# A change to a kernel

A Trainium2 kernel in raw Bass. Each change is traced through the code before it is run; then its result is given, and at the end why.

## The inputs

The reference program's inputs, by name, type and shape:

~~~text
x: float32 [32, 256, 256]
ctx_1024: float32 [32, 256, 256]
mask_BxSxS2_fk0: float32 [32, 256, 256]
L0_xattn_Wq: float32 [256, 256]
L0_xattn_bq: float32 [256]
L0_xattn_Wk: float32 [256, 256]
L0_xattn_bk: float32 [256]
L0_xattn_Wv: float32 [256, 256]
L0_xattn_bv: float32 [256]
L0_xattn_Wo: float32 [256, 256]
L0_xattn_bo: float32 [256]
L0_xattn_Wg: float32 [256, 256]
L0_xattn_bg: float32 [256]
L0_xattn_W1: float32 [1024, 256]
L0_xattn_b1: float32 [1024]
L0_xattn_W2: float32 [256, 1024]
L0_xattn_b2: float32 [256]
L0_xattn_g1: float32 [256]
L0_xattn_be1: float32 [256]
L0_xattn_g2: float32 [256]
L0_xattn_be2: float32 [256]
L1_xattn_qkv_w: float32 [768, 256]
L1_xattn_sa_out_w: float32 [256, 256]
L1_xattn_sa_out_b: float32 [256]
L1_xattn_r_w1: float32 [128, 256]
L1_xattn_r_b1: float32 [128]
L1_xattn_r_w2: float32 [1, 128]
L1_xattn_r_b2: float32 [1]
L1_xattn_ca_in_w: float32 [768, 256]
L1_xattn_ca_in_b: float32 [768]
L1_xattn_ca_out_w: float32 [256, 256]
L1_xattn_ca_out_b: float32 [256]
L1_xattn_ff_w1: float32 [1024, 256]
L1_xattn_ff_b1: float32 [1024]
L1_xattn_ff_w2: float32 [256, 1024]
L1_xattn_ff_b2: float32 [256]
L1_xattn_n1_g: float32 [256]
L1_xattn_n1_b: float32 [256]
L1_xattn_n2_g: float32 [256]
L1_xattn_n2_b: float32 [256]
L1_xattn_n3_g: float32 [256]
L1_xattn_n3_b: float32 [256]
~~~

## The kernel

This version passes the check below. Parts that the changes do not touch are left out, as marked.

~~~python
from contextlib import ExitStack
import numpy as np
import concourse.bass as bass
from concourse import mybir
F32 = mybir.dt.float32
F32R = mybir.dt.float32r
BF16 = mybir.dt.bfloat16
FP16 = mybir.dt.float16
ACT = mybir.ActivationFunctionType
ALU = mybir.AluOpType
AX = mybir.AxisListType
P = 128
B, S, D = 32, 256, 256
H, HD = 16, 16
HH = H // 2
TT = S // P
KC = D // P
FF = 1024
NQ = FF // D
BLOCK = 64
NBLK = S // BLOCK
EPS = 1e-5
UNIT = KC * D
QSLOTS = (0, 1, 2, 0, 1, 0)
KSLOTS = (0, 0, 0, 1, 1, 2)
ROWS = len(QSLOTS) * HD
VC = 3 * HD + 1
BLOCKED = 1e30
FUTURE = 3e38
UNITS = (["q0", "k0", "v0", "o0", "g0"] + [f"up0_{i}" for i in range(NQ)] + [f"down0_{i}" for i in range(NQ)]
         + ["q1", "k1", "v1", "o1", "q2", "k2", "v2", "o2"]
         + [f"up1_{i}" for i in range(NQ)] + [f"down1_{i}" for i in range(NQ)])
U = {n: i for i, n in enumerate(UNITS)}
NORM_OF = {"q0": 0, "k0": 0, "v0": 0, "q1": 2, "k1": 2, "v1": 2, "q2": 3}
NORM_OF.update({f"up0_{i}": 1 for i in range(NQ)})
NORM_OF.update({f"up1_{i}": 4 for i in range(NQ)})
SCALE_OF = {"q0": -0.25, "q1": -0.0625, "q2": -0.25}
BIASED = [n for n in UNITS if n in NORM_OF] + ["k2", "v2"]
BCOL = {n: 2 * i for i, n in enumerate(BIASED)}
NBC = 2 * len(BIASED)
# ... lines 41 to 43 left out
NSMALL = RB2 + 1
USES = {
    0: [("tr0", 2), ("qk0", 2), ("v", 2), ("qk1", 2)],
    1: [("tro", 0), ("trc", 1), ("out", 0), ("tr1", 1)] + [(f"up{q}", 1) for q in range(NQ)]
       + [("down", 0), ("tr2", 1), ("qk0", 0), ("v", 1), ("qk1", 0)],
    2: [("tro", 2), ("out", 2), ("tr3", 2), ("v", 2), ("qk0", 2), ("qk1", 2)],
    3: [("tro", 0), ("out", 1), ("tr4", 0)] + [(f"up{q}", 0) for q in range(NQ)] + [("down", 1)],
}
NU = {k: len(v) for k, v in USES.items()}
IDX = {k: {n: i for i, (n, _) in enumerate(v)} for k, v in USES.items()}
BANK = {k: {n: b for n, b in v} for k, v in USES.items()}
TRS = {0: ["tr0"], 1: ["tro", "trc", "tr1", "tr2"], 2: ["tro", "tr3"], 3: ["tro", "tr4"]}
CHAIN = {1: 0, 3: 0, 0: 1, 2: 1}
RING = {(0, 0): 0, (0, 1): 1, (1, 0): 2, (1, 1): 0, (2, 0): 1, (2, 1): 2}
FFN_LAYER = {1: 0, 3: 1}
EXP_LAG, TURN_LAG, SPLIT_LAG, AV_LAG, OUT_LAG = 1, 2, 3, 5, 6
RING3 = 3
STAGES = RING3
GROUP = 4
NG = H // GROUP
HEADS = [(0, 0), (1, -1), (2, -2)]
TURN = len(HEADS) * H
PIECES = {
    0: [(-26, "mask"), (-22, "stats0"), (-21, "norm0"), (-20, "tr0"), (-18, "qk0"), (-16, "v"), (-14, "qk1")],
    1: [(22, "tro"), (22, "trc"), (23, "out"), (24, "stats1"), (25, "norm1"), (26, "tr1"), (27, "up0"),
        (28, "up1"), (29, "down0"), (31, "up2"), (33, "down1"), (35, "up3"), (37, "down2"), (40, "down3"),
        (40, "stats2"), (41, "norm2"), (42, "tr2"), (44, "qk0"), (46, "v"), (49, "qk1")],
    2: [(64, "carry_ctx"), (86, "tro"), (87, "out"), (90, "stats3"), (91, "norm3"), (93, "tr3"), (102, "v"),
        (105, "qk0"), (110, "qk1"), (126, "carry_x")],
    3: [(150, "tro"), (151, "out"), (152, "stats4"), (153, "norm4"), (154, "tr4"), (155, "up0"), (156, "up1"),
        (157, "down0"), (158, "up2"), (159, "down1"), (160, "up3"), (161, "down2"), (163, "down3")],
}
def in_turn(wanted):
    return [(w, -(at // TURN)) for at, w in sorted(wanted, key=lambda x: x[0] % TURN)]
def when(k, name):
    return next(at for at, n in PIECES[k] if n == name)
CHAINS = [in_turn([(when(k, first), k) for k, first in ends])
          for ends in ([(1, "tro"), (3, "tro")], [(0, "tr0"), (2, "tro")])]
BUILDS = in_turn([(when(k, "qk0"), k) for k in range(3)])
NORMS = in_turn([(when(k, f"norm{n}"), n) for n, k in enumerate([0, 1, 1, 2, 3])])
class Seq:
    def __init__(self, reg, off):
        self.reg, self.off = reg, off
    def __add__(self, n):
        return Seq(self.reg, self.off + n)
    def count(self, per, k):
        n = self.off * per + k
        return n if self.reg is None else self.reg * per + n
    def index(self):
        return self.off if self.reg is None else self.reg + self.off
def wait(eng, sem, value):
    if not isinstance(value, int) or value > 0:
        eng.wait_ge(sem, value)
def program(nc, x, ctx_in, mask, weights, small, rows, rw1, out):
    with ExitStack() as stack:
        def sb(name, shape, dt=F32):
            return stack.enter_context(nc.sbuf_tensor(name, shape, dt))
        def ps(name, shape):
            return stack.enter_context(nc.psum_tensor(name, shape, F32))
        made = {}
        def sem(name):
            if name not in made:
                made[name] = stack.enter_context(nc.semaphore(name))
            return made[name]
        WH = sb("WH", [P, len(UNITS) * UNIT], F32R)
        WL = sb("WL", [P, len(UNITS) * UNIT], F32R)
        QS = [sb(f"QS{r}", [ROWS, HH, S], BF16) for r in range(3)]
        KS = [sb(f"KS{r}", [ROWS, HH, S], BF16) for r in range(3)]
        X = [sb(f"X{n}", [P, TT, D]) for n in range(5)]
# ... lines 113 to 115 left out
        XH, XL = [[sb(f"X{w}{n}", [P, KC, S], F32R) for n in range(2)] for w in "HL"]
        CH, CL = [[sb(f"C{w}{n}", [P, KC, S], F32R) for n in range(2)] for w in "HL"]
        parts = [sb(f"parts{c}", [P, 3, 2, S], BF16) for c in range(2)]
        rest = sb("rest", [P, TT, D])
        V = [sb(f"V{a}", [P, TT, H, VC], BF16) for a in range(3)]
        PR = sb("PR", [P, RING3, TT, S])
        nmax = sb("nmax", [P, RING3, TT])
        PH = [sb(f"PH{n}", [P, KC, TT, P], FP16) for n in range(RING3)]
        PL = [sb(f"PL{n}", [P, KC, TT, P], FP16) for n in range(RING3)]
# ... lines 125 to 130 left out
        R = sb("R", [P, 5, D])
# ... lines 132 to 149 left out
        SC = [ps(f"SC{n}", [P, TT, S]) for n in range(2)]
        PT = [ps(f"PT{n}", [P, KC, TT, P]) for n in range(2)]
        AV = ps("AV", [P, TT * GROUP, VC])
        T = [ps(f"T{n}", [P, 2, S]) for n in range(3)]
        def wait_apart(eng, *waits):
            waits = [(m, v if isinstance(v, int) else eng.to_reg(v)) for m, v in waits]
            eng.wait_ge(sem("small_loaded"), 16)
            for m, v in waits:
                wait(eng, m, v)
        def w_in(W, unit, kc, lo=0, n=D):
            at = U[unit] * UNIT + kc * D + lo
            return W[:, at:at + n]
        x_v = x.rearrange("b (t p) d -> b p t d", p=P)
        c_v = ctx_in.rearrange("b (t p) d -> b p t d", p=P)
        m_v = mask.rearrange("b (t p) d -> b p t d", p=P)
        o_v = out.rearrange("b (t p) d -> b p t d", p=P)
        def exists(seq):
            return seq.reg is not None or 0 <= seq.off < B
        def back(order, what, seq):
            at = [w for w, _ in order].index(what)
            turn = seq + -order[at][1]
            for _ in range(4 * len(order)):
                at -= 1
                if at < 0:
                    at, turn = at + len(order), turn + -1
                if exists(turn + order[at][1]):
                    return order[at][0], turn + order[at][1]
            return None
        def stream(eng, loop, attn_step, piece, shift=0):
            def turn(i):
                prev = back(HEADS, 0, i) if exists(i + -3) else None
                work = [(at % TURN + shift, name, k, i + -(at // TURN)) for k in PIECES for at, name in PIECES[k]]
                if i.reg is None and i.off == 1:
                    work.append((5, "router", None, Seq(None, 0)))
                work.sort(key=lambda w: w[0])
                for n, (a, off) in enumerate(HEADS):
                    cur = (a, i + off) if exists(i + off) else None
                    for s in range(H):
                        attn_step(cur, prev, s)
                        for at, name, k, seq in work:
                            if at == H * n + s and exists(seq):
                                piece(name, k, seq)
                    prev = cur
            for n in range(-1, 3):
                turn(Seq(None, n))
            with loop(3, B - 1) as i:
                turn(Seq(i, 0))
            for n in range(B - 1, B + 3):
                turn(Seq(None, n))
        def head(cur, prev, s, lag):
            if s - lag >= 0:
                return None if cur is None else (*cur, s - lag)
            return None if prev is None else (*prev, H + s - lag)
        slot_of = {a: n for n, (a, _) in enumerate(HEADS)}
        def place(a, h):
            return (H * slot_of[a] + h) % RING3
        def before(a, seq, h, n):
            if h - n >= 0:
                return a, seq, h - n
            old = back(HEADS, a, seq)
            if old is None:
                return None
            at, turn = slot_of[a], seq + -dict(HEADS)[a]
            follows = HEADS[at - 1][0] == old[0] and (turn + (HEADS[at - 1][1] - (at == 0))).off == old[1].off
            return (*old, H + h - n) if follows else (*old, H - 1)
        def low_before(k, name, seq):
            names = {0: ["qk0", "v", "qk1"], 1: ["qk0", "v", "qk1"], 2: ["v", "qk0", "qk1"]}
            n = names[k].index(name) - 1
            if n < 0:
                old = back(BUILDS, k, seq)
                if old is None:
                    return sem("qk_low0"), 0
                (k, seq), n = old, 2
            name = names[k][n]
            if name == "v":
                return sem(f"v_low{k}"), seq.count(1, 1)
            return sem(f"qk_low{k}"), seq.count(2, int(name[2]) + 1)
        def reader_of_scores(a):
            return sem(f"exp_done{a}") if a == 2 else sem(f"min_done{a}")
        def bank_free(eng, k, name, seq):
            n, bank = IDX[k][name], BANK[k][name]
            earlier = [i for i in range(n) if USES[k][i][1] == bank]
            if earlier:
                wait(eng, sem(f"t{k}_freed"), seq.count(NU[k], earlier[-1] + 1))
            else:
                old = back(CHAINS[CHAIN[k]], k, seq)
                if old:
                    pk, pseq = old
                    last = max(i for i in range(NU[pk]) if USES[pk][i][1] == bank)
                    wait(eng, sem(f"t{pk}_freed"), pseq.count(NU[pk], last + 1))
        def mm_done(k, name, seq):
            return sem(f"t{k}_product"), seq.count(NU[k], IDX[k][name] + 1)
        def freed(k, name, seq):
            return sem(f"t{k}_freed"), seq.count(NU[k], IDX[k][name] + 1)
        def tr_high(k, name, seq):
            return sem(f"t{k}_tr_high"), seq.count(len(TRS[k]), TRS[k].index(name) + 1)
        X_OF_NORM = {0: 0, 1: 1, 2: 2, 3: 3, 4: 4}
        TR_OF_NORM = {0: (0, "tr0"), 1: (1, "tr1"), 2: (1, "tr2"), 3: (2, "tr3"), 4: (3, "tr4")}
        def x_ready(eng, n, seq):
            if n == 0:
                wait(eng, sem("x_loaded"), seq.count(16, 16))
            else:
                k, name = {1: (1, "out"), 2: (1, "down"), 3: (2, "out"), 4: (3, "out")}[n]
                wait(eng, *freed(k, name, seq))
        units = list(UNITS)
        block = stack.enter_context(nc.Block())
        @block.sync
        def _(sp):
            def sp_wait(semaphore, value):
                wait_apart(sp, (semaphore, value))
# ... lines 260 to 268 left out
            def load_x(seq):
                sp_wait(*freed(1, "out", seq + -1))
                sp.dma_start(X[0][:, :, :], x_v[seq.index()]).then_inc(sem("x_loaded"), 16)
            def load_mask(seq):
                sp_wait(sem("min_done0"), seq.count(H, 0))
                sp.dma_start(mask_add[0][:, :, :], m_v[seq.index()]).then_inc(sem("mask_loaded"), 16)
            def load_ctx(seq):
                sp_wait(*mm_done(1, "trc", seq + -1))
                sp.dma_start(ctx_tok[:, :, :], c_v[seq.index()]).then_inc(sem("ctx_loaded"), 16)
            def stacks(a, c, seq):
                sp_wait(sem(f"qk_low{a}"), seq.count(2, c + 1))
                at = 2 * [w for w, _ in HEADS].index(a) + c
                turn = seq + -dict(HEADS)[a]
                for n in (at - 3, at - 6, at - 9):
                    old, off = HEADS[n % 6 // 2]
                    user = turn + (n // 6 + off)
                    if exists(user):
                        sp_wait(sem(f"scores_done{old}"), user.count(H, H if n % 2 else HH))
                        break
# ... lines 288 to 292 left out
            PLAN = {
# ... lines 294 to 302 left out
            def step(a, s, i):
                for what, *args, off in PLAN.get((a, s), []):
                    seq = i + off
                    if not exists(seq):
                        continue
                    if what == "stack":
                        stacks(*args, seq)
                    elif what == "store":
                        sp_wait(*freed(3, "down", seq))
                        sp.dma_start(o_v[seq.index()], X[4][:, :, :]).then_inc(sem("stored"), 16)
                    else:
                        {"mask": load_mask, "ctx": load_ctx, "x": load_x}[what](seq)
            def turn(i):
                for a, _ in HEADS:
                    for s in range(H):
                        step(a, s, i)
            for n in range(-1, 3):
                turn(Seq(None, n))
            with sp.Fori(3, B - 1) as i:
                turn(Seq(i, 0))
            for n in range(B - 1, B + 3):
                turn(Seq(None, n))
            sp.wait_ge(sem("stored"), 16 * B)
        @block.gpsimd
        def _(pool):
            pool.memset(ident[:, :], 0.0).then_inc(sem("pool_zeroed"), 1)
            pool.memset(mask_add[1][:, :, :], 0.0).then_inc(sem("pool_zeroed"), 1)
            pool.memset(mhalf[:, :], -0.5).then_inc(sem("pool_zeroed"), 1)
            for a in range(3):
                pool.memset(V[a][:, :, :, 3 * HD:VC], 1.0).then_inc(sem("ones_set"), 1)
            pool.wait_ge(sem("pool_zeroed"), 3)
            pool.affine_select(out=ident[:, :], in_=ident[:, :], compare_op=ALU.not_equal, fill=1.0, base=0,
                               pattern=[[-1, P]], channel_multiplier=1).then_inc(sem("ident_ready"), 1)
            for t in range(TT):
                pool.affine_select(out=mask_add[1][:, t, :], in_=mask_add[1][:, t, :], compare_op=ALU.is_ge,
                                   fill=FUTURE, base=P * t, pattern=[[-1, S]],
                                   channel_multiplier=1).then_inc(sem("causal_ready"), 1)
            def attn_step(cur, prev, s):
                pass
            def piece(name, k, seq):
                if name == "mask":
                    wait_apart(pool, (sem("mask_loaded"), seq.count(16, 16)))
                    pool.tensor_scalar(mask_add[0][:, :, :], mask_add[0][:, :, :], 1.0, -1e9, ALU.subtract,
                                       ALU.mult).then_inc(sem("mask_made"), 1)
                elif name == "carry_ctx":
                    wait_apart(pool, freed(1, "trc", seq), mm_done(2, "qk1", seq + -1))
                    pool.tensor_copy(CH[1][:, :, :], CH[0][:, :, :])
                    pool.tensor_copy(CL[1][:, :, :], CL[0][:, :, :]).then_inc(sem("ctx_carried"), 1)
                elif name == "carry_x":
                    wait(pool, sem("ln3_xhat"), seq.count(1, 1))
                    wait(pool, sem("stored"), seq.count(16, 0))
                    row = R[:, 3, :].unsqueeze(1).to_broadcast([P, TT, D])
                    pool.tensor_tensor(X[4][:, :, :], X[3][:, :, :], row, ALU.add).then_inc(sem("x_biased3"), 1)
                elif name.startswith("stats"):
                    n = int(name[5])
                    wait_apart(pool, (sem(f"ln{n}_moments"), seq.count(1, 1)))
                    pool.tensor_scalar_add(veps[:, :], mv[:, :, 1], EPS).then_inc(sem(f"ln{n}_veps"), 1)
                    wait(pool, sem(f"ln{n}_veps"), seq.count(1, 1))
                    pool.tensor_tensor(rstd[:, :], veps[:, :], mhalf[:, :], ALU.pow).then_inc(sem(f"ln{n}_rstd"), 1)
                elif name.startswith("norm"):
                    n = int(name[4])
                    if n == 3:
                        return
                    xn = X[X_OF_NORM[n]]
                    wait(pool, sem(f"ln{n}_xhat"), seq.count(1, 1))
                    row = R[:, n, :].unsqueeze(1).to_broadcast([P, TT, D])
                    pool.tensor_tensor(xn[:, :, :], xn[:, :, :], row, ALU.add).then_inc(sem(f"x_biased{n}"), 1)
                elif name in ("qk0", "qk1"):
                    c = int(name[2])
                    wait_apart(pool, freed(k, name, seq))
                    pool.tensor_copy(parts[c][:, 1, :, :], rest[:, :, :]).then_inc(sem(f"qk_mid{k}"), 1)
                    wait(pool, sem(f"qk_mid{k}"), seq.count(2, c + 1))
                    pool.tensor_tensor(parts[c][:, 2, :, :], rest[:, :, :], parts[c][:, 1, :, :],
                                       ALU.subtract).then_inc(sem(f"qk_low{k}"), 1)
                elif name == "v":
                    wait_apart(pool, freed(k, name, seq))
                    pool.tensor_copy(V[k][:, :, :, HD:2 * HD],
                                     rest[:, :, :].rearrange("p t (h f) -> p t h f", f=HD)).then_inc(sem(f"v_mid{k}"), 1)
                    wait(pool, sem(f"v_mid{k}"), seq.count(1, 1))
                    pool.tensor_tensor(V[k][:, :, :, 2 * HD:3 * HD], rest[:, :, :].rearrange("p t (h f) -> p t h f", f=HD),
                                       V[k][:, :, :, HD:2 * HD], ALU.subtract).then_inc(sem(f"v_low{k}"), 1)
                elif name in ("up0", "up1", "up2", "up3"):
                    q = int(name[2])
                    wait(pool, sem(f"h_high{k}"), seq.count(NQ, q + 1))
                    pool.tensor_tensor(hl[q % 2][:, :, :], hf[:, :, :], hh[q % 2][:, :, :],
                                       ALU.subtract).then_inc(sem(f"h_low{k}"), 1)
            stream(pool, pool.Fori, attn_step, piece)
        @block.scalar
        def _(act):
            def attn_step(cur, prev, s):
                at = head(cur, prev, s, SPLIT_LAG)
                if at:
                    a, seq, h = at
                    wait(act, sem(f"turned{a}"), seq.count(H, h + 1))
                    old = before(a, seq, h, RING3)
                    if old:
                        wait(act, sem(f"av_done{old[0]}"), old[1].count(H, old[2] + 1))
                    if a == 1:
                        act.activation(PH[place(a, h)][:, 0, :, :], PT[h % 2][:, 0, :, :], ACT.Copy)
                        act.activation(PH[place(a, h)][:, 1, 1, :], PT[h % 2][:, 1, 1, :], ACT.Copy).then_inc(
                            sem(f"p_high{a}"), 1)
                    else:
                        act.activation(PH[place(a, h)][:, :, :, :], PT[h % 2][:, :, :, :], ACT.Copy).then_inc(
                            sem(f"p_high{a}"), 1)
                at = head(cur, prev, s, EXP_LAG)
                if at:
                    a, seq, h = at
                    wait(act, sem(f"min_done{a}"), seq.count(H, h + 1))
                    if a == 2:
                        old = before(a, seq, h, RING3)
                        if old:
                            wait(act, sem(f"turned{old[0]}"), old[1].count(H, old[2] + 1))
                    for qt in range(TT):
                        n = P if a == 1 and qt == 0 else S
                        src = SC[h % 2][:, qt, 0:n] if a == 2 else PR[:, place(a, h), qt, 0:n]
                        ins = act.activation(PR[:, place(a, h), qt, 0:n], src, ACT.Exp,
                                             bias=nmax[:, place(a, h), qt:qt + 1], scale=-1.0)
                    ins.then_inc(sem(f"exp_done{a}"), 1)
            def piece(name, k, seq):
                if name.startswith("tr"):
                    wait(act, *mm_done(k, name, seq))
                    dst = CH[0] if name == "trc" else XH[CHAIN[k]]
                    if name == "trc":
                        wait(act, sem("ctx_carried"), seq.count(1, 0))
                    act.activation(dst[:, :, :], T[BANK[k][name]][:, :, :], ACT.Copy).then_inc(sem(f"t{k}_tr_high"), 1)
                elif name in ("qk0", "qk1"):
                    c = int(name[2])
                    wait(act, *mm_done(k, name, seq))
                    old = back(BUILDS, k, seq)
                    if old:
                        wait(act, sem(f"stack{old[0]}_{c}"), old[1].count(192, 192))
                    for side, w in enumerate("qk"):
                        b = BCOL[f"{w}{k}"] + c
                        ins = act.activation(parts[c][:, 0, side, :], T[BANK[k][name]][:, side, :], ACT.Identity,
                                             bias=bcol[:, b:b + 1])
                    ins.then_inc(sem(f"qk_high{k}"), 1)
                elif name == "v":
                    wait(act, *mm_done(k, name, seq))
                    wait(act, sem(f"av_done{k}"), seq.count(H, 0))
                    act.activation(V[k][:, :, :, 0:HD],
                                   T[BANK[k][name]][:, :, :].rearrange("p t (h f) -> p t h f", f=HD),
                                   ACT.Copy).then_inc(sem(f"v_high{k}"), 1)
                elif name in ("up0", "up1", "up2", "up3"):
                    q = int(name[2])
                    wait(act, *mm_done(k, name, seq))
                    if q:
                        wait(act, sem(f"h_low{k}"), seq.count(NQ, q))
                    else:
                        old = back(CHAINS[0], k, seq)
                        if old:
                            wait(act, sem(f"h_low{old[0]}"), old[1].count(NQ, NQ))
                    for j in range(KC):
                        b = BCOL[f"up{FFN_LAYER[k]}_{q}"] + j
                        ins = act.activation(hf[:, j, :], T[BANK[k][name]][:, j, :], ACT.Relu,
                                             bias=bcol[:, b:b + 1])
                    ins.then_inc(sem(f"t{k}_freed"), 1)
                    if q >= 2:
                        wait(act, sem(f"down_part{k}"), seq.count(2, q - 1))
                    wait(act, *freed(k, name, seq))
                    act.activation(hh[q % 2][:, :, :], hf[:, :, :], ACT.Copy).then_inc(sem(f"h_high{k}"), 1)
                elif name == "router":
                    act.wait_ge(sem("router_hidden"), 1)
                    act.activation(rhid[:, :], T[1][:, 0, 0:NBLK], ACT.Relu,
                                   bias=smalls[:, RB1:RB1 + 1]).then_inc(sem("router_relu"), 1)
            stream(act, act.Fori, attn_step, piece)
        @block.vector
        def _(dve):
            dve.wait_ge(sem("small_loaded"), 16)
            dve.wait_ge(sem("rows_loaded"), 16)
            dve.wait_ge(sem("bg_loaded"), 16)
            dve.tensor_tensor(R[:, 0, :], R[:, 0, :], xhat[:, 1, :], ALU.add).then_inc(sem("row0_summed"), 1)
            for n, u in enumerate(units):
                dve.wait_ge(sem(f"w_loaded{n % STAGES}"), 16 * (n // STAGES + 1))
                st, full = stage[:, n % STAGES, :, :], wfull[n % 2]
                if n >= 2:
                    dve.wait_ge(sem("w_split"), n - 1)
                for kc in range(KC):
                    g = GAIN0 + 2 * NORM_OF[u] + kc if u in NORM_OF else None
                    scale = SCALE_OF.get(u, 1.0)
                    if g is None:
                        ins = dve.tensor_copy(full[:, kc, :], st[:, kc, :])
                    else:
# ... lines 485 to 515 left out
                if u[0] == "o":
                    a = int(u[1])
                    r = (0, 2, 3)[a]
                    dve.wait_ge(sem("row_product"), a + 1)
                    if a == 0:
                        dve.wait_ge(sem("row0_summed"), 1)
                    dve.tensor_tensor(R[:, r, :], T[1][:, 0, :], R[:, r, :], ALU.add).then_inc(sem("row_ready"), 1)
                dve.wait_ge(sem("w_high"), n + 1)
                dve.tensor_tensor(WL[:, at], flat, WH[:, at], ALU.subtract).then_inc(sem("w_split"), 1)
            dve.wait_ge(sem("w_split"), len(units))
            dve.wait_ge(sem("row_ready"), 3)
            dve.wait_ge(sem("bias_scaled"), 3)
            dve.wait_ge(sem("bias_col"), len(BIASED))
            dve.tensor_copy(keep[:, 0:1], smalls[:, 0:1]).then_inc(sem("start_done"), 1)
            def attn_step(cur, prev, s):
                at = head(cur, prev, s, 0)
                if at:
                    a, seq, h = at
                    scores = (sem(f"scores_done{a}"), seq.count(H, h + 1))
                    if a == 2:
                        wait(dve, *scores)
                        dve.tensor_reduce(nmax[:, place(a, h), :], SC[h % 2][:, :, :], axis=AX.X,
                                          op=ALU.min).then_inc(sem("min_done2"), 1)
                    else:
                        waits = [scores]
                        old = before(a, seq, h, RING3)
                        if old:
                            waits.append((sem(f"turned{old[0]}"), old[1].count(H, old[2] + 1)))
                        if h == 0:
                            waits.append((sem("mask_made"), seq.count(1, 1)) if a == 0 else
                                         (sem("sparse_ready"), TT))
                        wait_apart(dve, *waits)
                        for qt in range(TT):
                            n = P if a == 1 and qt == 0 else S
                            ins = dve.tensor_tensor_reduce(
                                out=PR[:, place(a, h), qt, 0:n], in0=SC[h % 2][:, qt, 0:n],
                                in1=mask_add[a][:, qt, 0:n], scale=1.0, scalar=3.4e38, op0=ALU.add, op1=ALU.min,
                                accum_out=nmax[:, place(a, h), qt:qt + 1])
                        ins.then_inc(sem(f"min_done{a}"), 1)
                out = head(cur, prev, s, OUT_LAG)
                if out and out[2] % GROUP == GROUP - 1:
                    a, seq, h = out
                    wait(dve, sem(f"av_done{a}"), seq.count(H, h + 1))
                    old = before(a, seq, h, GROUP)
                    if old:
                        wait(dve, sem(f"o_ready{old[0]}"), old[1].count(NG, old[2] // GROUP + 1))
                    dve.reciprocal(orec[:, :], AV[:, :, 3 * HD])
                    dve.tensor_reduce(osum[:, :, :], AV[:, :, 0:3 * HD].rearrange("p g (r f) -> p g f r", r=3),
                                      axis=AX.X, op=ALU.add).then_inc(sem(f"o_sum{a}"), 1)
                at = head(cur, prev, s, SPLIT_LAG)
                if at:
                    a, seq, h = at
                    wait(dve, sem(f"p_high{a}"), seq.count(H, h + 1))
                    low, turned, high = PL[place(a, h)], PT[h % 2], PH[place(a, h)]
                    if a == 1:
                        dve.tensor_tensor(low[:, 0, :, :], turned[:, 0, :, :], high[:, 0, :, :], ALU.subtract)
                        dve.tensor_tensor(low[:, 1, 1, :], turned[:, 1, 1, :], high[:, 1, 1, :],
                                          ALU.subtract).then_inc(sem("p_low1"), 1)
                    else:
                        dve.tensor_tensor(low[:, :, :, :], turned[:, :, :, :], high[:, :, :, :],
                                          ALU.subtract).then_inc(sem(f"p_low{a}"), 1)
                if out and out[2] % GROUP == GROUP - 1:
                    a, seq, h = out
                    g = h // GROUP
                    wait(dve, sem(f"o_sum{a}"), seq.count(NG, g + 1))
                    if g == 0:
                        old = back(HEADS, a, seq)
                        if old:
                            wait(dve, *mm_done(old[0] + 1, "tro", old[1]))
                    dve.tensor_tensor(
                        o_tok[:, :, g * GROUP * HD:(g + 1) * GROUP * HD].rearrange("p t (h f) -> p t h f", f=HD),
                        osum[:, :, :].rearrange("p (t h) f -> p t h f", h=GROUP),
                        orec[:, :].rearrange("p (t h) -> p t h", h=GROUP).unsqueeze(3).to_broadcast([P, TT, GROUP, HD]),
                        ALU.mult).then_inc(sem(f"o_ready{a}"), 1)
            def piece(name, k, seq):
                if name.startswith("stats"):
                    n = int(name[5])
# ... lines 593 to 612 left out
                elif name.startswith("tr"):
                    wait(dve, *tr_high(k, name, seq))
                    high, low = (CH[0], CL[0]) if name == "trc" else (XH[CHAIN[k]], XL[CHAIN[k]])
                    dve.tensor_tensor(low[:, :, :], T[BANK[k][name]][:, :, :], high[:, :, :],
                                      ALU.subtract).then_inc(sem(f"t{k}_freed"), 1)
                elif name in ("qk0", "qk1"):
# ... lines 619 to 671 left out
                        for half in range(2):
                            at = slice(half * BLOCK, (half + 1) * BLOCK)
                            n = 2 * t + half
                            ins = dve.tensor_copy(keep_q[at, t:t + 1], keep[at, n:n + 1])
                    ins.then_inc(sem("keep_steps"), 1)
                    dve.wait_ge(sem("keep_steps"), 2)
                    for t in range(TT):
                        dve.tensor_scalar(rest[:, t, :], keep_k[:, 0, :], keep_q[:, t:t + 1], -BLOCKED, ALU.mult,
                                          ALU.mult).then_inc(sem("keep_steps"), 1)
                        dve.wait_ge(sem("keep_steps"), 3 + 2 * t)
                        dve.tensor_scalar_add(rest[:, t, :], rest[:, t, :], BLOCKED).then_inc(sem("keep_steps"), 1)
                        dve.wait_ge(sem("keep_steps"), 4 + 2 * t)
                        dve.tensor_tensor(mask_add[1][:, t, :], mask_add[1][:, t, :], rest[:, t, :],
                                          ALU.max).then_inc(sem("sparse_ready"), 1)
            stream(dve, dve.Fori, attn_step, piece)
        @block.tensor
        def _(pe):
            pe.wait_ge(sem("small_loaded"), 16)
            for n, u in enumerate(units):
                if u in NORM_OF:
                    pe.wait_ge(sem(f"w_loaded{n % STAGES}"), 16 * (n // STAGES + 1))
                    if n:
                        pe.wait_ge(sem("bias_col"), len([v for v in units[:n] if v in BCOL]))
                    s0 = SHIFT0 + 2 * NORM_OF[u]
                    for oc in range(KC):
                        for kc in range(KC):
                            ins = pe.matmul(T[0][:, 0, BCOL[u] + oc:BCOL[u] + oc + 1],
                                            stage[:, n % STAGES, kc, oc * P:(oc + 1) * P], smalls[:, s0 + kc:s0 + kc + 1],
                                            start=(kc == 0), stop=(kc == KC - 1))
# ... lines 701 to 713 left out
            def three(out, stat, move, first, last, lone=True):
                (sh, sl), (mh, ml) = stat, move
                pe.matmul(out, sh, mh, start=first, stop=False, skip_group_check=not lone)
                pe.matmul(out, sh, ml, start=False, stop=False, skip_group_check=not lone)
                return pe.matmul(out, sl, mh, start=False, stop=last, skip_group_check=not lone)
            def features(out, unit, oc, xh, xl):
                for kc in range(KC):
                    ins = three(out, (w_in(WH, unit, kc, oc * P, P), w_in(WL, unit, kc, oc * P, P)),
                                (xh[:, kc, :], xl[:, kc, :]), kc == 0, kc == KC - 1)
                return ins
            def tokens(out, t, terms):
                for n, (unit, xh, xl) in enumerate(terms):
                    at = slice(t * P, (t + 1) * P)
                    for kc in range(KC):
                        ins = three(out, (xh[:, kc, at], xl[:, kc, at]), (w_in(WH, unit, kc), w_in(WL, unit, kc)),
                                    n == 0 and kc == 0, n == len(terms) - 1 and kc == KC - 1)
                return ins
            def attn_step(cur, prev, s):
                at = head(cur, prev, s, 0)
                if at:
                    a, seq, h = at
                    c, h8, r = h // HH, h % HH, RING[(a, h // HH)]
                    if h8 == 0:
                        wait(pe, sem(f"stack{a}_{c}"), seq.count(192, 192))
                    old = before(a, seq, h, 2)
                    if old:
                        wait(pe, reader_of_scores(old[0]), old[1].count(H, old[2] + 1))
                    for qt in range(TT):
                        n = P if a == 1 and qt == 0 else S
                        ins = pe.matmul(SC[h % 2][:, qt, 0:n], QS[r][:, h8, qt * P:(qt + 1) * P],
                                        KS[r][:, h8, 0:n], start=True, stop=True)
                    ins.then_inc(sem(f"scores_done{a}"), 1)
                at = head(cur, prev, s, TURN_LAG)
                if at:
                    a, seq, h = at
                    wait(pe, sem(f"exp_done{a}"), seq.count(H, h + 1))
                    old = before(a, seq, h, 2)
                    if old:
                        wait(pe, sem(f"p_low{old[0]}"), old[1].count(H, old[2] + 1))
                    for qt in range(TT):
                        for kc in range(1 if a == 1 and qt == 0 else KC):
                            ins = pe.transpose(PT[h % 2][:, kc, qt, :], PR[:, place(a, h), qt, kc * P:(kc + 1) * P],
                                               ident[:, :])
                    ins.then_inc(sem(f"turned{a}"), 1)
                at = head(cur, prev, s, AV_LAG)
                if at:
                    a, seq, h = at
                    if h == 0:
                        wait(pe, sem(f"v_low{a}"), seq.count(1, 1))
                    if h % GROUP == 0:
                        old = before(a, seq, h, 1)
                        if old:
                            wait(pe, sem(f"o_sum{old[0]}"), old[1].count(NG, old[2] // GROUP + 1))
                    wait(pe, sem(f"p_low{a}"), seq.count(H, h + 1))
                    for qt in range(TT):
                        nk = 1 if a == 1 and qt == 0 else KC
                        for kc in range(nk):
                            for half in (PH, PL):
                                ins = pe.matmul(AV[:, qt * GROUP + h % GROUP, :], half[place(a, h)][:, kc, qt, :], V[a][:, kc, h, :],
                                                start=(kc == 0 and half is PH), stop=(kc == nk - 1 and half is PL))
                    ins.then_inc(sem(f"av_done{a}"), 1)
            def turn_tile(src, bank):
                for t in range(TT):
                    for kc in range(KC):
                        ins = pe.transpose(T[bank][:, kc, t * P:(t + 1) * P], src[:, t, kc * P:(kc + 1) * P],
                                           ident[:, :])
                return ins
            def piece(name, k, seq):
                if name.startswith("tr"):
                    if name == "trc":
# ... lines 784 to 827 left out
                elif name.startswith("down"):
# ... lines 829 to 832 left out
                    for t in range(TT):
                        at = slice(t * P, (t + 1) * P)
                        for kc in range(KC):
                            unit = f"down{FFN_LAYER[k]}_{q}"
                            ins = three(T[BANK[k]["down"]][:, t, :], (hh[q % 2][:, kc, at], hl[q % 2][:, kc, at]),
                                        (w_in(WH, unit, kc), w_in(WL, unit, kc)),
                                        q == 0 and t == 0 and kc == 0, q == NQ - 1 and kc == KC - 1, lone=False)
                    if q < 2:
                        ins.then_inc(sem(f"down_part{k}"), 1)
                    elif q == NQ - 1:
                        ins.then_inc(sem(f"t{k}_product"), 1)
                elif name == "router":
                    pe.wait_ge(sem("rw1_loaded"), 16)
                    pe.wait_ge(sem("k_means"), 1)
                    wait(pe, *freed(1, "v", Seq(None, 0)))
                    for c in range(KC):
                        ins = pe.matmul(T[1][:, 0, 0:NBLK], router_w1[:, c, :], kmean[:, c, :], start=(c == 0),
                                        stop=(c == KC - 1))
                    ins.then_inc(sem("router_hidden"), 1)
                    pe.wait_ge(sem("router_relu"), 1)
                    pe.wait_ge(sem("w2_spread"), 1)
                    pe.matmul(T[1][:, 1, 0:NBLK], router_w2, rhid[:, :], start=True,
                              stop=True).then_inc(sem("router_score"), 1)
                    pe.wait_ge(sem("keep_steps"), 1)
            stream(pe, pe.Fori, attn_step, piece)
def kernel(**inputs):
    import numpy as _np
    import concourse.bacc as _bacc
    from concourse import mybir as _mybir
    from concourse.bass_utils import run_bass_kernel_spmd as _run
    def l0(n):
        return _np.asarray(inputs["L0_xattn_" + n])
    def l1(n):
        return _np.asarray(inputs["L1_xattn_" + n])
    def by_feature(w):
        return w.reshape(KC, HH, HD, -1).transpose(0, 2, 1, 3).reshape(D, -1)
    def unit(w):
        return w.T.reshape(KC, P, D).transpose(1, 0, 2).reshape(P, UNIT)
    def cols(v):
        return v.reshape(-1, P).T
    zero = _np.zeros(D, _np.float32)
    qkv, ca, cab = l1("qkv_w"), l1("ca_in_w"), l1("ca_in_b")
    w = {"q0": by_feature(l0("Wq")), "k0": by_feature(l0("Wk")), "v0": l0("Wv"), "o0": l0("Wo"), "g0": l0("Wg"),
         "q1": by_feature(qkv[0:D]), "k1": by_feature(qkv[D:2 * D]), "v1": qkv[2 * D:], "o1": l1("sa_out_w"),
         "q2": by_feature(ca[0:D]), "k2": by_feature(ca[D:2 * D]), "v2": ca[2 * D:], "o2": l1("ca_out_w")}
    b = {"q0": by_feature(l0("bq")), "k0": by_feature(l0("bk")), "v0": l0("bv"), "q1": zero, "k1": zero, "v1": zero,
         "q2": by_feature(cab[0:D]), "k2": by_feature(cab[D:2 * D]), "v2": cab[2 * D:]}
    for layer, (w1, b1, w2) in enumerate([(l0("W1"), l0("b1"), l0("W2")), (l1("ff_w1"), l1("ff_b1"), l1("ff_w2"))]):
        for q in range(NQ):
            at = slice(q * D, (q + 1) * D)
            w[f"up{layer}_{q}"], b[f"up{layer}_{q}"] = w1[at], b1[at]
            w[f"down{layer}_{q}"] = w2[:, at]
    norms = [(l0("g1"), l0("be1")), (l0("g2"), l0("be2")), (l1("n1_g"), l1("n1_b")), (l1("n2_g"), l1("n2_b")),
             (l1("n3_g"), l1("n3_b"))]
    small = _np.concatenate([cols(b[n]) for n in BIASED] + [cols(g) for g, _ in norms] + [cols(s) for _, s in norms]
                            + [cols(l1("r_b1")), cols(l1("r_w2")), _np.broadcast_to(l1("r_b2"), (P, 1))], axis=1)
    rows = _np.stack([l0("bo"), l0("b2"), l1("sa_out_b"), l1("ca_out_b"), l1("ff_b2"), l0("bg")])
    rw1 = by_feature(l1("r_w1").T).reshape(KC, P, P).transpose(1, 0, 2)
    arrays = {
        "x": inputs["x"], "ctx_in": inputs["ctx_1024"], "mask": inputs["mask_BxSxS2_fk0"],
        "weights": _np.stack([unit(w[n]) for n in UNITS]), "small": small,
        "rows": _np.broadcast_to(rows, (P, 6, D)), "rw1": rw1,
    }
    arrays = {n: _np.ascontiguousarray(a) for n, a in arrays.items()}
    nc = _bacc.Bacc("TRN2", target_bir_lowering=False, num_devices=1, dynamic_dma_scratch_size=1024)
    args = [nc.dram_tensor(n, a.shape, _mybir.dt.from_np(a.dtype), kind="ExternalInput").ap()
            for n, a in arrays.items()]
    out = nc.dram_tensor("out", (B, S, D), _mybir.dt.float32, kind="ExternalOutput").ap()
    program(nc, *args, out)
    r = _run(nc, [arrays], core_ids=[0])
    return r.results[0]["out"]
~~~

## The check

Each version is built for the chip and then run in the instruction-level simulator with its race detector on. The run must end, and the outputs must be finite and agree with the reference within bounds. A version can fail by a data race, a semaphore race, a deadlock, NaN or inf, wrong values, a read of memory that it has not written, or a refusal by the build. The simulator fills memory that was never written with NaN and refuses most reads of bytes that still belong to an earlier tile. The race detector takes semaphore waits and drains, with what follows from them, as order. Queue order serves between TensorE's matmuls and transposes, except in the row-tile case below; on another engine it does not order a compute instruction's write after an earlier compute instruction's read, whatever the distance. It also counts as data races, when nothing orders them, two engines on one PSUM bank and 32-partition quadrant, reads included; two matmuls from different row tiles of one tiling mode into one bank and quadrant; and two Pool instructions in which different Q7 cores both read or both write the same 16 partitions, the cores being counted from each operand's start partition. A wait on an engine's compute instruction covers its earlier compute instructions. Most reads of SBUF or PSUM bytes last written under another tensor's name are refused, padding included.

## Change 1, to the kernel above

~~~diff
--- before.py
+++ after.py
@@ -56,7 +56,7 @@
 CHAIN = {1: 0, 3: 0, 0: 1, 2: 1}
 RING = {(0, 0): 0, (0, 1): 1, (1, 0): 2, (1, 1): 0, (2, 0): 1, (2, 1): 2}
 FFN_LAYER = {1: 0, 3: 1}
-EXP_LAG, TURN_LAG, SPLIT_LAG, AV_LAG, OUT_LAG = 1, 2, 3, 5, 6
+EXP_LAG, TURN_LAG, SPLIT_LAG, AV_LAG, OUT_LAG = 1, 2, 3, 4, 5
 RING3 = 3
 STAGES = RING3
 GROUP = 4
@@ -175,7 +175,7 @@
                 if exists(turn + order[at][1]):
                     return order[at][0], turn + order[at][1]
             return None
-        def stream(eng, loop, attn_step, piece, shift=0):
+        def stream(eng, loop, order, piece, shift=0):
             def turn(i):
                 prev = back(HEADS, 0, i) if exists(i + -3) else None
                 work = [(at % TURN + shift, name, k, i + -(at // TURN)) for k in PIECES for at, name in PIECES[k]]
@@ -185,10 +185,13 @@
                 for n, (a, off) in enumerate(HEADS):
                     cur = (a, i + off) if exists(i + off) else None
                     for s in range(H):
-                        attn_step(cur, prev, s)
-                        for at, name, k, seq in work:
-                            if at == H * n + s and exists(seq):
-                                piece(name, k, seq)
+                        for part in order:
+                            if part is not PIECES:
+                                part(cur, prev, s)
+                                continue
+                            for at, name, k, seq in work:
+                                if at == H * n + s and exists(seq):
+                                    piece(name, k, seq)
                     prev = cur
             for n in range(-1, 3):
                 turn(Seq(None, n))
@@ -337,8 +340,6 @@
                 pool.affine_select(out=mask_add[1][:, t, :], in_=mask_add[1][:, t, :], compare_op=ALU.is_ge,
                                    fill=FUTURE, base=P * t, pattern=[[-1, S]],
                                    channel_multiplier=1).then_inc(sem("causal_ready"), 1)
-            def attn_step(cur, prev, s):
-                pass
             def piece(name, k, seq):
                 if name == "mask":
                     wait_apart(pool, (sem("mask_loaded"), seq.count(16, 16)))
@@ -386,10 +387,10 @@
                     wait(pool, sem(f"h_high{k}"), seq.count(NQ, q + 1))
                     pool.tensor_tensor(hl[q % 2][:, :, :], hf[:, :, :], hh[q % 2][:, :, :],
                                        ALU.subtract).then_inc(sem(f"h_low{k}"), 1)
-            stream(pool, pool.Fori, attn_step, piece)
+            stream(pool, pool.Fori, [PIECES], piece)
         @block.scalar
         def _(act):
-            def attn_step(cur, prev, s):
+            def high(cur, prev, s):
                 at = head(cur, prev, s, SPLIT_LAG)
                 if at:
                     a, seq, h = at
@@ -404,6 +405,7 @@
                     else:
                         act.activation(PH[place(a, h)][:, :, :, :], PT[h % 2][:, :, :, :], ACT.Copy).then_inc(
                             sem(f"p_high{a}"), 1)
+            def exps(cur, prev, s):
                 at = head(cur, prev, s, EXP_LAG)
                 if at:
                     a, seq, h = at
@@ -464,7 +466,7 @@
                     act.wait_ge(sem("router_hidden"), 1)
                     act.activation(rhid[:, :], T[1][:, 0, 0:NBLK], ACT.Relu,
                                    bias=smalls[:, RB1:RB1 + 1]).then_inc(sem("router_relu"), 1)
-            stream(act, act.Fori, attn_step, piece)
+            stream(act, act.Fori, [high, exps, PIECES], piece)
         @block.vector
         def _(dve):
             dve.wait_ge(sem("small_loaded"), 16)
@@ -527,7 +529,7 @@
             dve.wait_ge(sem("bias_scaled"), 3)
             dve.wait_ge(sem("bias_col"), len(BIASED))
             dve.tensor_copy(keep[:, 0:1], smalls[:, 0:1]).then_inc(sem("start_done"), 1)
-            def attn_step(cur, prev, s):
+            def minimum(cur, prev, s):
                 at = head(cur, prev, s, 0)
                 if at:
                     a, seq, h = at
@@ -552,6 +554,7 @@
                                 in1=mask_add[a][:, qt, 0:n], scale=1.0, scalar=3.4e38, op0=ALU.add, op1=ALU.min,
                                 accum_out=nmax[:, place(a, h), qt:qt + 1])
                         ins.then_inc(sem(f"min_done{a}"), 1)
+            def sums(cur, prev, s):
                 out = head(cur, prev, s, OUT_LAG)
                 if out and out[2] % GROUP == GROUP - 1:
                     a, seq, h = out
@@ -562,6 +565,7 @@
                     dve.reciprocal(orec[:, :], AV[:, :, 3 * HD])
                     dve.tensor_reduce(osum[:, :, :], AV[:, :, 0:3 * HD].rearrange("p g (r f) -> p g f r", r=3),
                                       axis=AX.X, op=ALU.add).then_inc(sem(f"o_sum{a}"), 1)
+            def low_half(cur, prev, s):
                 at = head(cur, prev, s, SPLIT_LAG)
                 if at:
                     a, seq, h = at
@@ -574,6 +578,8 @@
                     else:
                         dve.tensor_tensor(low[:, :, :, :], turned[:, :, :, :], high[:, :, :, :],
                                           ALU.subtract).then_inc(sem(f"p_low{a}"), 1)
+            def outputs(cur, prev, s):
+                out = head(cur, prev, s, OUT_LAG)
                 if out and out[2] % GROUP == GROUP - 1:
                     a, seq, h = out
                     g = h // GROUP
@@ -683,7 +689,7 @@
                         dve.wait_ge(sem("keep_steps"), 4 + 2 * t)
                         dve.tensor_tensor(mask_add[1][:, t, :], mask_add[1][:, t, :], rest[:, t, :],
                                           ALU.max).then_inc(sem("sparse_ready"), 1)
-            stream(dve, dve.Fori, attn_step, piece)
+            stream(dve, dve.Fori, [low_half, PIECES, sums, minimum, outputs], piece)
         @block.tensor
         def _(pe):
             pe.wait_ge(sem("small_loaded"), 16)
@@ -728,7 +734,7 @@
                         ins = three(out, (xh[:, kc, at], xl[:, kc, at]), (w_in(WH, unit, kc), w_in(WL, unit, kc)),
                                     n == 0 and kc == 0, n == len(terms) - 1 and kc == KC - 1)
                 return ins
-            def attn_step(cur, prev, s):
+            def scores(cur, prev, s):
                 at = head(cur, prev, s, 0)
                 if at:
                     a, seq, h = at
@@ -743,6 +749,7 @@
                         ins = pe.matmul(SC[h % 2][:, qt, 0:n], QS[r][:, h8, qt * P:(qt + 1) * P],
                                         KS[r][:, h8, 0:n], start=True, stop=True)
                     ins.then_inc(sem(f"scores_done{a}"), 1)
+            def turn(cur, prev, s):
                 at = head(cur, prev, s, TURN_LAG)
                 if at:
                     a, seq, h = at
@@ -755,6 +762,7 @@
                             ins = pe.transpose(PT[h % 2][:, kc, qt, :], PR[:, place(a, h), qt, kc * P:(kc + 1) * P],
                                                ident[:, :])
                     ins.then_inc(sem(f"turned{a}"), 1)
+            def products(cur, prev, s):
                 at = head(cur, prev, s, AV_LAG)
                 if at:
                     a, seq, h = at
@@ -854,7 +862,7 @@
                     pe.matmul(T[1][:, 1, 0:NBLK], router_w2, rhid[:, :], start=True,
                               stop=True).then_inc(sem("router_score"), 1)
                     pe.wait_ge(sem("keep_steps"), 1)
-            stream(pe, pe.Fori, attn_step, piece)
+            stream(pe, pe.Fori, [scores, turn, products, PIECES], piece)
 def kernel(**inputs):
     import numpy as _np
     import concourse.bacc as _bacc
~~~

### Trace

1. Hunks in order.
- Constants: AV_LAG 5 to 4 and OUT_LAG 6 to 5. Touches bank AV, PH/PL/V reads, osum, orec, o_tok, and semaphores av_done, o_sum, o_ready.
- `stream`: takes an `order` list. Each step runs its parts in turn, and `PIECES` marks where the pieces run.
- Pool: the empty `attn_step` is removed; order is `[PIECES]`.
- ACT: split into `high` and `exps`; order `[high, exps, PIECES]`.
- DVE: split into `minimum`, `sums`, `low_half`, `outputs`; order `[low_half, PIECES, sums, minimum, outputs]`. Touches SC, PR, nmax, PT, PL, AV, osum, orec, o_tok.
- PE: split into `scores`, `turn`, `products`; order `[scores, turn, products, PIECES]`.

2. Names. The `turn` inside `@block.tensor` is a different scope from the inner `turn` of `stream`. `order` in `stream` does not disturb `back(HEADS, 0, i)`, which receives its own argument. `outputs` recomputes `out = head(cur, prev, s, OUT_LAG)`. `part is not PIECES` is an identity test on the global dict, and no function equals it. Python runs.

3. Order per engine at step s, with h as head number:
- PE: scores(s), turn(s-2), products(s-4), pieces. ACT: high(s-3), exps(s-1), pieces. Both keep the old internal order.
- DVE: low_half(s-3), pieces(s), sums(s-5), minimum(s), outputs(s-5). Before the change, minimum, sums, low_half and outputs all came before the pieces.

4. Does moving low_half first break a wait? It waits `p_high{a}` for s-3, which comes from ACT step s. ACT waits `turned` for s-3, from PE step s-1. That PE turn waits `exp_done` for s-3 from ACT step s-2, and `p_low` for s-5 from DVE step s-2. All are earlier. Closed.

5. PH/PL ring of 3: `high` for s-3 waits `av_done` of s-6, produced by PE step s-2. PL is written after `p_high`, so that wait carries over. products(s-4) waits `p_low` of s-4, from DVE step s-1. Closed.

6. PR and nmax ring: minimum(s) with a of 0 or 1 waits `turned` of s-3, PE step s-1, and that transpose itself waited `exp_done`. With a == 2 it waits `scores_done2`. PE had by then issued turn(s-3), which waited `exp_done` of s-3, and then scores(s); so the last reader of that nmax slot has finished. Closed.

7. Does minimum(s) after pieces(s) close a cycle? A DVE piece may need the PE piece or ACT piece of step s. PE scores(s) needs the score reader of s-2: minimum at DVE step s-2, or exps at ACT step s-1. PE turn(s-2) needs exps at ACT step s-1, whose minimum is DVE step s-2. ACT exps(s-1) needs minimum of s-1, DVE step s-1. None needs DVE's minimum(s). Closed for minimum.

8. AV bank. PE reuses it at each group start: `if h % GROUP == 0:` with `old = before(a, seq, h, 1)` and `wait(pe, sem(f"o_sum{old[0]}"), old[1].count(NG, old[2] // GROUP + 1))`. DVE sums reads AV and then increments `o_sum`. `reciprocal` precedes the reduce, and a wait on the reduce covers it. Exclusion on the bank holds. osum and orec are guarded by the `o_ready` wait. No race is visible here.

9. Which DVE step supplies that `o_sum`? products at step s handles h = s-4, a group start when local s is a multiple of 4. It waits for head s-5, which sums handles at local step s with OUT_LAG 5. So it is the same step s, and DVE now runs pieces(s) first. Formerly products with lag 5 and sums with lag 6 also met in one step, but sums preceded the pieces. Question: is there a DVE piece at a step divisible by 4 that needs PE's piece of that same step?

10. `PIECES[0]` has `(-20, "tr0")`. -20 % 48 = 28, and -(-20 // 48) = 1, so it runs at step 28 for sequence i+1. Step 28 is n = 1, local s = 12, head set a = 1 with sequence i-1. `shift` is 0 on every engine.

11. First turns:
- i = -1: no attention exists. tr0 for sequence 0 runs freely.
- i = 0: slot 1 has sequence -1, so cur is None. At s = 12, products returns nothing. tr0 for sequence 1 runs. At step 16, products of a = 0, h = 12 waits sums of h = 11 on DVE step 16. The only PE/DVE-type entry there is k = 3 up3 (160), with sequence -3, absent. Passes.
- i = 1, slot 0: at steps 4, 8, 12 and 16 the k = 3 pieces belong to sequence -2 and are absent. Step 20 has no piece. Step 24 has stats1, whose input `out` was a piece of step 23. Passes, so far as printed.

12. i = 1, step 28. PE products: a = 1, seq 0, h = 12-4 = 8. 8 % 4 == 0, and before gives (1, 0, 7). The wait is `o_sum1` >= 0*4 + 7//4 + 1 = 2. That second increment comes from DVE sums with h = 12-5 = 7, step 28, and from nowhere earlier: the first came from h = 3 at step 24.

13. DVE at step 28 first runs low_half (h = 9, PE step 27, fine), then piece tr0 for sequence 2: `wait(dve, *tr_high(k, name, seq))`, that is `t0_tr_high` >= 2*1 + 0 + 1 = 3. ACT gives the third increment in its tr0 piece after `wait(act, *mm_done(k, name, seq))`, `t0_product` >= 2*4 + 0 + 1 = 9. Sequences 0 and 1 account for at most 8 of these: each of tr0, qk0, v, qk1 counts once. The ninth is the tr0 transposes of sequence 2, which PE issues in its piece at step 28. PE's tr body is partly left out, but `T[BANK[k][name]]` is PSUM being filled by transposes, and `mm_done` counts that product.

14. PE's order puts `products` before `PIECES`, so the tr0 transposes stand behind the wait of step 12. The ring is: PE products waits `o_sum1` = 2; DVE sums stands behind piece tr0; that waits `t0_tr_high` = 3; ACT waits `t0_product` = 9; PE's tr0 stands behind products. Each engine's stream is sequential and its waits block it, so no timing avoids this ring.

15. Other places repeat the pattern. Step 44, local s = 12 of slot 2, has `qk0` of k = 1, and products h = 8 needs sums h = 7 of that step. Its DVE body is left out and is not needed.

16. Ranking. The cycle is certain on every schedule and occurs in statically written turn 1, before any store finishes. The ring, bank and slot checks above showed no earlier race. The forecast is a deadlock at turn 1, step 28, between PE's AV group wait and DVE's tr0 piece.

Verdict before the run: it deadlocks (chance of passing: 3 in 100).

### Result

The version deadlocked.

~~~text
DeadlockException: Deadlock detected!
simulate(): machine quiescent with 8 timeline(s) still parked — deadlock:
  Core 0: PE waits for DVE, DVE waits for ACT, ACT waits for PE.
  The program has branches, so an instruction said to be still to come may never run.
  Core 0: PE is stuck at I-7889 (EventSemaphore, just before kernel.py:780): o_sum1 (Sem228) is 1 and must be >= 2. DVE I-4472 (TensorReduce, kernel.py:566) would add 1, but comes 3 instructions after I-4468, where DVE is stuck; 18 more instructions would add to it.
  Core 0: DVE is stuck at I-4468 (TensorTensor, kernel.py:622): t0_tr_high (Sem176) is 2 and must be >= 3. ACT I-1659 (Activation, kernel.py:429) would add 1, but ACT is stuck at it; 2 more instructions would add to it.
  Core 0: ACT is stuck at I-1659 (Activation, kernel.py:429): t0_product (Sem175) is 8 and must be >= 9. PE I-7901 (Matmult, kernel.py:786) would add 1, but comes 11 instructions after I-7889, where PE is stuck; 11 more instructions would add to it.
  Core 0: PL is stuck at I-825 (TensorTensor, kernel.py:388): h_high1 (Sem147) is 5 and must be >= 6. ACT I-1665 (Activation, kernel.py:464) would add 1, but comes 4 instructions after I-1659, where ACT is stuck; 14 more instructions would add to it.
  Core 0: SP is stuck at I-228 (EventSemaphore, just before kernel.py:294): qk_low0 (Sem114) is 4 and must be >= 5. PL I-830 (TensorTensor, kernel.py:376) would add 1, but comes 3 instructions after I-825, where PL is stuck; 5 more instructions would add to it.
~~~

## Trying a fix

Steps 9 and 12 to 14 found it: PE awaits `o_sum1` >= 2, DVE `t0_tr_high` >= 3, ACT `t0_product` >= 9. The DVE order list puts `PIECES` ahead of `sums`; only that placement needs mending, which also covers the places of step 15.

~~~diff
--- before.py
+++ after.py
@@ -690,5 +690,5 @@
                         dve.tensor_tensor(mask_add[1][:, t, :], mask_add[1][:, t, :], rest[:, t, :],
                                           ALU.max).then_inc(sem("sparse_ready"), 1)
-            stream(dve, dve.Fori, [low_half, PIECES, sums, minimum, outputs], piece)
+            stream(dve, dve.Fori, [low_half, sums, PIECES, minimum, outputs], piece)
         @block.tensor
         def _(pe):
~~~

At step s `sums` needs only `av_done` of head s-5, from PE's previous step, and an `o_ready` four steps old, so PE's group start passes and reaches its pieces. `low_half` needs only ACT's `high`, ahead of ACT's pieces. The lags and the late `minimum` and `outputs` stay; each `tro` still follows the last outputs by two steps. A left-out DVE, PE or SP line that relied on the old place of `minimum` is the remaining risk. Chance of passing: 89 in 100.

The patched version passed the check.

The pass confirms that putting `sums` ahead of `PIECES` on DVE opens the ring, and that the ring hid no second fault the check reports; the patched version was not run on a chip. It cures the fault with no added wait. It gives up only the place of DVE's pieces before `sums`; both lags, and `minimum` and `outputs` after the pieces, stay. PE's list, with `PIECES` ahead of `products`, may be another place to mend; it was not run.

## Why change 1 failed

The rule, from the code and the message, is that each engine's stream blocks at its wait, so an increment that another engine awaits ahead of its pieces has to precede the pieces that depend on what that engine issues behind that wait. Before the change DVE's `attn_step` issued the sums before the pieces. The Trainium skill's hang page names unsatisfiable semaphore waits as a cause of hangs, so a chip would likely hang too (not run).

The trace in hindsight. The forecast was right, with the real cause. Steps 12 to 14 decided it, and their counts hold.

Step 13 rested partly on PE's left-out `tr` body; the message settles this, since the missing `t0_product` increment is PE's I-7901, 11 instructions after the stuck wait. Step 11 leaned on the left-out `stats1` body; `o_sum1` at 1 shows that step 24 was passed. Step 15's further ring at step 44 stays not run in the failing order. The patched version issues `sums` before the pieces there as well.

To carry over. When attention parts and side pieces are reordered on in-order engines, list for each wait the step and the position within that step of its increment, and look for a ring where one engine runs the pieces before the part that another engine awaits ahead of its own pieces.
